# A change to a kernel

A Trainium2 kernel in raw Bass. Each change is traced through the code before it is run; then its result is given, and at the end why.

## The inputs

The reference program's inputs, by name, type and shape:

~~~text
L0_attn_a_x: float32 [4, 512, 128]
L0_attn_a_W: float32 [400, 128]
L0_attn_b_Wi: float32 [128, 128]
L0_attn_b_Wf: float32 [128, 128]
L0_attn_b_Wg: float32 [128, 128]
L0_attn_b_conv_i: float32 [128, 4]
L0_attn_b_conv_f: float32 [128, 4]
L0_attn_b_g_norm_weight: float32 [128]
L0_attn_b_Wo: float32 [128, 128]
L0_ffn_gate_w: float32 [8, 128]
L0_ffn_expert_bias: float32 [8]
L0_ffn_w1: float32 [8, 128, 352]
L0_ffn_w2: float32 [8, 352, 128]
L0_ffn_w3: float32 [8, 128, 352]
~~~

## The kernel

This version passes the check below. Parts that the changes do not touch are left out, as marked.

~~~python
from contextlib import ExitStack
import concourse.bass as bass
from concourse import mybir
F32 = mybir.dt.float32
BF16 = mybir.dt.bfloat16
I32 = mybir.dt.int32
U32 = mybir.dt.uint32
ALU = mybir.AluOpType
ACT = mybir.ActivationFunctionType
AX = mybir.AxisListType
ADD, SUB, MUL = ALU.add, ALU.subtract, ALU.mult
P = 128
B, T, C = 4, 512, 128
NT = B * T // P
TB = T // P
H, HS = 16, 8
VW = HS + 1
GH = 4
NG = H // GH
GROUPS = B * NG
# ... lines 21 to 23 left out
TOPK = 2
HT = NT // 2
JOBS = 23
# ... lines 27 to 32 left out
OFF = [(i, j) for i in range(1, TB) for j in range(i)]
PAIR = {ij: n for n, ij in enumerate(OFF + [(j, j) for j in range(TB)])}
NOFF = len(OFF)
UNITS = 10
PAIRS = UNITS // 2
def unit_plan():
    plan = []
    for r in range(0, GH, 2):
# ... lines 41 to 50 left out
def build(nc, x, W, Wi, Wf, Wg, conv_i, conv_f, gnw, Wo, gate_w, ebias, w1, w2, w3, out):
    x_rows = x.rearrange("b (t p) c -> p (b t) c", p=P)
    out_rows = out.rearrange("b (t p) c -> p (b t) c", p=P)
    xs_d = [nc.dram_tensor(f"scaled_rows{m}", [HT * TOPK * P, C], F32, kind="Internal").ap() for m in range(4)]
    parts_d = nc.dram_tensor("parts", [2, 2, H, 5, HS, T], BF16, kind="Internal").ap()
    gates_d = nc.dram_tensor("gates", [2, 2, H, 3, T], BF16, kind="Internal").ap()
    yr_d = [nc.dram_tensor(f"token_out{m}", [(HT * TOPK + JOBS) * P, C], F32, kind="Internal").ap() for m in range(4)]
    with ExitStack() as ctx:
        def sb(name, shape, dt=F32):
            return ctx.enter_context(nc.sbuf_tensor(name, shape, dt))
        def sem(name):
            return ctx.enter_context(nc.semaphore(name))
        ps = ctx.enter_context(nc.psum_tensor("ps", [P, 8, 512], F32))
        ident = sb("ident", [P, P])
        identb = sb("identb", [P, P], BF16)
# ... lines 66 to 68 left out
        onesb = sb("onesb", [P, P], BF16)
        negmask = sb("negmask", [P, TB, P], BF16)
# ... lines 71 to 74 left out
        zeros = sb("zeros", [P, C])
# ... lines 76 to 81 left out
        WT = sb("WT", [P, 3 * C + H])
        gwT = sb("gwT", [P, NE])
        xt = sb("xt", [P, NT, C])
        xh = sb("xh", [P, NT, C])
        xT = sb("xT", [P, NT * P])
        xs = xT[:, :].rearrange("p (i k c) -> p i k c", i=HT, k=TOPK)
# ... lines 88 to 105 left out
        own = {"dve": (nc.vector, s_dve), "act": (nc.scalar, s_act), "pool": (nc.gpsimd, s_pool)}
        def link(ins, who="dve"):
            count[who] += 1
            engine, done = own[who]
            ins.then_inc(done, 1)
            engine.wait_ge(done, count[who])
        def bc(ap, shape):
            return ap.to_broadcast(shape)
# ... lines 114 to 116 left out
        def batch(b):
            return slice(TB * b, TB * b + TB)
        def norm_stats_half(hf):
            v = nc.vector
            t = slice(HT * hf, HT * hf + HT)
# ... lines 122 to 128 left out
        def norm_root_half(hf):
            g = nc.gpsimd
            t = slice(HT * hf, HT * hf + HT)
            g.wait_ge(s_var, hf + 1)
            g.tensor_tensor(lnr[:, t], lnv[:, t], mhalf[:, :], ALU.pow).then_inc(s_std, 1)
        def norm_apply_half(hf):
            v = nc.vector
            v.wait_ge(s_std, hf + 1)
            for i in range(HT * hf, HT * hf + HT):
                v.tensor_scalar(xh[:, i, :], xt[:, i, :], mv[:, i, 0:1], lnr[:, i:i + 1], SUB, MUL).then_inc(s_norm, 1)
# ... lines 139 to 157 left out
        def norm_apply(n, b):
# ... lines 159 to 161 left out
            for i in range(TB * b, TB * b + TB):
                v.tensor_scalar(xh[:, i, :], xt[:, i, :], mv[:, i, 0:1], lnr[:, i:i + 1], SUB, MUL).then_inc(s_norm, 1)
        def turn_tensor(n, b, bank):
            pe = nc.tensor
            pe.wait_ge(s_norm, TB * (norm_number(n, b) + 1))
            for k in range(TB):
                ins = pe.transpose(ps[:, bank, P * k:P * k + P], xh[:, TB * b + k, :], ident[:, :])
            ins.then_inc(s_xTp, 1)
        def turn_scalar(n, b, bank):
            a = nc.scalar
            a.wait_ge(s_xTp, norm_number(n, b) + 1)
            stored = {1: hf_of(b), 2: 1 + hf_of(b), 3: 1 + hf_of(b)}.get(n, 0)
            if stored:
                a.wait_ge(s_xs, 32 * stored)
            a.activation(xT[:, 512 * b:512 * b + 512], ps[:, bank, :], ACT.Copy).then_inc(s_xT, 1)
        def hf_of(b):
            return b // 2
        L8 = sb("L8", [P, HT, NE])
        V8 = sb("V8", [P, HT, NE])
        Q8 = sb("Q8", [P, HT, NE])
        oh = sb("oh", [P, TOPK, HT, NE])
        m1 = sb("m1", [P, HT])
        m2 = sb("m2", [P, HT])
        wts = sb("wts", [P, TOPK, HT])
        chosen = sb("chosen", [P, HT, NE], BF16)
        totE = sb("totE", [P, NE, HT])
        cumE = sb("cumE", [P, NE, HT])
        base = sb("base", [P, HT, NE])
        tiles = sb("tiles", [P, NE])
        ends = sb("ends", [P, NE])
        first = sb("first", [P, NE])
        cmp16 = sb("cmp16", [P, NE, HT])
        cmpj = sb("cmpj", [P, JOBS, NE])
        Q16 = sb("Q16", [P, TOPK, HT, NE])
        slotf = sb("slotf", [P, TOPK, HT])
        sloti = sb("sloti", [P, TOPK, HT], I32)
        jobi = sb("jobi", [P, TOPK, HT], I32)
        jobof = sb("jobof", [P, TOPK, HT])
        lane = sb("lane", [P, TOPK, HT])
        injob = sb("injob", [P, TOPK * HT, JOBS], BF16)
        injobid = sb("injobid", [P, TOPK * HT, 2, JOBS], BF16)
        idf = sb("idf", [P, JOBS])
        padf = sb("padf", [P, JOBS])
        idh = sb("idh", [P, JOBS])
        id_in = sb("id_in", [P, 2, JOBS], U32)
        id_out = sb("id_out", [P, 2, JOBS], U32)
        jobf = sb("jobf", [P, JOBS])
        job_expert = sb("job_expert", [P, 2, JOBS], I32)
        room = sb("room", [P, (2 * B + B) * T])
        qk = room[:, 0:2 * B * T].rearrange("p (n b t) -> p n b t", n=2, b=B)
        GT = room[0:H, 2 * B * T:3 * B * T].rearrange("p (b t) -> p b t", b=B)
        w13 = room[:, 0:NE * 2 * HID].rearrange("p (e m h) -> p e m h", e=NE, m=2)
        room2 = sb("room2", [P, 2 * 3 * T])
        part = room2[:, :].bitcast(BF16).rearrange("p (a n k t) -> p a n k t", a=2, n=2, k=3)
        rest = sb("rest", [P, 2, T])
# ... lines 217 to 222 stand in the diff
        def asb(name, shape, dt=F32):
            return att.enter_context(nc.sbuf_tensor(name, shape, dt))
        QS = asb("QS", [102, 2, 8, T], BF16)
        KS = asb("KS", [102, 2, 8, T], BF16)
        PP = asb("PP", [P, 2, UNITS, 512])
        mx = asb("mx", [P, B, 2])
        mxa = asb("mxa", [P, B, 2])
        fs = asb("fs", [P, B])
        feps = asb("feps", [P, B])
        va = asb("va", [P, NT, H, VW])
        z = asb("z", [P, NT, H])
        az = asb("az", [P, NT, H])
        lg = asb("lg", [P, NT, H])
        Gt = asb("Gt", [P, B, TB, H])
        Ct = asb("Ct", [P, B, TB, H])
        dec = asb("dec", [P, B, NOFF, H])
        rowf = asb("rowf", [P, B, TB, H])
        gr = rest[0:H, 0, :]
        vp = asb("vp", [P, 2, NOFF, H, VW])
        A = asb("A", [P, 3, 1024])
        Wrows = A[:, 0, 0:3 * C].rearrange("p (n c) -> p n c", n=3)
        Wgr = A[0:H, 0, 3 * C:4 * C]
        gwr = A[0:NE, 0, 4 * C:5 * C]
        E = asb("E", [P, 4, 512])
        OT = asb("OT", [P, 7, P])
        tmp = asb("tmp", [P, 3, GH, VW])
        YS = asb("YS", [P, TB, H, VW])
        rn = asb("rn", [P, TB, H])
        s_wT = sem("s_wT")
        s_wTc = sem("s_wTc")
        s_qkp = sem("s_qkp")
        s_qk = sem("s_qk")
        s_vzp = sem("s_vzp")
        s_vz = sem("s_vz")
        s_l = sem("s_l")
        s_lg = sem("s_lg")
        s_gp = sem("s_gp")
        s_gt = sem("s_gt")
        s_dif = sem("s_dif")
        s_exp = sem("s_exp")
        s_gTp = sem("s_gTp")
        s_gT = sem("s_gT")
        s_mx = sem("s_mx")
        s_mxa = sem("s_mxa")
        s_fs = sem("s_fs")
        s_part = sem("s_part")
        s_gpart = sem("s_gpart")
        s_vp = sem("s_vp")
# ... lines 271 to 276 stand in the diff
        s_Q = sem("s_Q")
        s_D = sem("s_D")
        s_E = sem("s_E")
        s_PD = sem("s_PD")
        s_pv = sem("s_pv")
        s_Oo = sem("s_Oo")
        s_Od = sem("s_Od")
        s_OT = sem("s_OT")
        s_Y = sem("s_Y")
        s_xa = sem("s_xa")
# ... lines 287 to 293 stand in the diff
            for b in range(B):
                sp.dma_start(xt[:, TB * b:TB * b + TB, :], x_rows[:, TB * b:TB * b + TB, :]).then_inc(s_x, 16)
            sp.dma_start(Wrows[:, :, :], W[0:3 * C, :].rearrange("(n p) c -> p n c", p=P)).then_inc(s_w, 16)
            sp.dma_start(Wgr[:, :], W[3 * C:3 * C + H, :]).then_inc(s_w, 16)
            sp.dma_start(gwr[:, :], gate_w).then_inc(s_w, 16)
            sp.dma_start(ebt[:, :], ebias.partition_broadcast(P)).then_inc(s_eb, 16)
        def fill_sync():
            sp = nc.sync
            sp.wait_ge(s_const, 4)
# ... lines 303 to 310 stand in the diff
                sp.wait_ge(s_part, PARTS * (b + 1))
                if b >= 2:
                    sp.wait_ge(s_stack[0], STACKS * (b - 1))
                    sp.wait_ge(s_stack[1], STACKS * (b - 1))
                for which, pieces in ((0, 3), (1, 5)):
                    for k in range(pieces):
                        sp.dma_start(parts_d[b % 2, which, :, k, :, :], part[:, b % 2, which, k % 3, :]).then_inc(s_store, 16)
                sp.wait_ge(s_gpart, GPARTS * (b + 1))
                for n2 in range(2):
                    sp.dma_start(gates_d[b % 2, n2], gp[:, n2, :, :]).then_inc(s_store, 16)
# ... lines 321 to 336 stand in the diff
                link(g.memset(t[:], v), who="pool")
            def triangle(t, op, fill, base, pattern, cm):
                g.affine_select(out=t[:], in_=t[:], compare_op=op, fill=fill, base=base,
                                pattern=pattern, channel_multiplier=cm).then_inc(s_const, 1)
            part1(ident, 0.0)
            triangle(ident, ALU.not_equal, 1.0, 0, [[-1, P]], 1)
            part1(tri, 1.0)
            triangle(tri, ALU.is_ge, 0.0, 0, [[1, P]], -1)
            g.memset(zeros[:, :], 0.0).then_inc(s_const, 1)
            g.memset(onesb[:, :], 1.0).then_inc(s_const, 1)
            g.memset(ones[:, :], 1.0).then_inc(s_const, 1)
            g.memset(va[:, :, :, HS:VW], 1.0).then_inc(s_const, 1)
            link(g.memset(mhalf[:, :], -0.5), who="pool")
            norm_root_half(0)
            part1(identb, 0.0)
            triangle(identb, ALU.not_equal, 1.0, 0, [[-1, P]], 1)
            part1(negmask, 0.0)
            triangle(negmask, ALU.is_ge, NEG, 0, [[0, TB], [1, P]], -1)
            norm_root_half(1)
            bound_pool(0)
            part1(trib, 1.0)
            triangle(trib, ALU.is_ge, 0.0, -1, [[1, P]], -1)
            g.iota(iom8[:, :], [[1, NE]], base=-8, channel_multiplier=0, allow_small_or_imprecise_dtypes=True).then_inc(s_const, 1)
            g.iota(iojob[:, :], [[1, JOBS]], base=0, channel_multiplier=0, allow_small_or_imprecise_dtypes=True).then_inc(s_const, 1)
            g.iota(io128[:, :], [[P, HT]], base=0, channel_multiplier=0, allow_small_or_imprecise_dtypes=True).then_inc(s_const, 1)
            g.iota(iolane[:, :], [[1, P]], base=0, channel_multiplier=0, allow_small_or_imprecise_dtypes=True).then_inc(s_const, 1)
            g.iota(idhi[:, :], [[1, 1]], base=HT * TOPK, channel_multiplier=HT * TOPK, allow_small_or_imprecise_dtypes=True).then_inc(s_const, 1)
            g.iota(idpad[:, :], [[P, JOBS]], base=HT * TOPK * (P + 1), channel_multiplier=1, allow_small_or_imprecise_dtypes=True).then_inc(s_const, 1)
            g.iota(idlo[:, :, :], [[1, TOPK], [TOPK, HT]], base=0, channel_multiplier=0, allow_small_or_imprecise_dtypes=True).then_inc(s_const, 1)
            part1(carry1, 1.0)
            g.memset(carry1[:, :, 0:1], 0.0).then_inc(s_const, 1)
            for n in range(NOFF):
                decayed_pool(0, n)
            bound_pool(1)
        def bound_pool(hf):
            g = nc.gpsimd
            g.wait_ge(s_mx, 4 * (hf + 1))
            b2 = slice(2 * hf, 2 * hf + 2)
            g.partition_all_reduce(mxa[:, b2, :].rearrange("p b n -> p (b n)"), mx[:, b2, :].rearrange("p b n -> p (b n)"),
                                   P, bass.bass_isa.ReduceOp.max).then_inc(s_mxa, 1)
        def weights_tensor():
            pe = nc.tensor
            pe.wait_ge(s_const, 1)
            pe.wait_ge(s_w, 48)
            for n in range(3):
                pe.transpose(ps[:, 7, P * n:P * n + P], Wrows[:, n, :], ident[:, :])
            pe.transpose(ps[:, 7, 3 * P:3 * P + H], Wgr[:, :], ident[0:H, 0:H])
            pe.transpose(ps[:, 7, 3 * P + H:3 * P + H + NE], gwr[:, :], ident[0:NE, 0:NE]).then_inc(s_wT, 1)
        def proj_tensor(b):
# ... lines 386 to 392 left out
            for n in range(2):
                if b:
                    pe.wait_ge(s_qk, 2 * b - 1 + n)
                pe.matmul(ps[:, 2 + n, :], WT[:, C * n:C * n + C], xT[:, T * b:T * b + T],
# ... lines 397 to 399 left out
            for t in range(TB):
                i = TB * b + t
                ins = pe.matmul(ps[:, 4 + t // 2, 256 * (t % 2):256 * (t % 2) + C + H], xT[:, P * i:P * i + P],
                                WT[:, 2 * C:3 * C + H], start=True, stop=True)
            ins.then_inc(s_vzp, 1)
# ... lines 405 to 423 left out
        def proj_scalar(b):
            a = nc.scalar
            if b == 0:
                a.wait_ge(s_wT, 1)
                a.activation(WT[:, :], ps[:, 7, 0:3 * C + H], ACT.Copy).then_inc(s_wTc, 1)
                a.activation(gwT[:, :], ps[:, 7, 3 * C + H:3 * C + H + NE], ACT.Copy).then_inc(s_wTc, 1)
# ... lines 430 to 433 left out
            a.wait_ge(s_vzp, b + 1)
            a.wait_ge(s_const, 6)
            for t in range(0, TB, 2):
                i = TB * b + t
                src = ps[:, 4 + t // 2, :].rearrange("p (n c) -> p n c", n=2)
                for k in range(2):
                    a.activation(va[:, i + k, :, 0:HS], src[:, k, 0:C].rearrange("p (h d) -> p h d", h=H), ACT.Copy)
                a.activation(z[:, i:i + 2, :], src[:, :, C:C + H], ACT.Copy).then_inc(s_vz, 1)
        def gates_scalar(hf):
            a = nc.scalar
            t = slice(HT * hf, HT * hf + HT)
# ... lines 445 to 448 left out
        def decays_scalar(hf):
            a = nc.scalar
            b2 = slice(2 * hf, 2 * hf + 2)
# ... lines 452 to 454 left out
        def gates_vector(hf):
            v = nc.vector
            t = slice(HT * hf, HT * hf + HT)
            b2 = slice(2 * hf, 2 * hf + 2)
# ... lines 459 to 461 left out
            own, whole = (ps[:, 6, o:o + HT * H].rearrange("p (b t h) -> p b t h", b=2, t=TB) for o in (0, HT * H))
            v.tensor_copy(Gt[:, b2, 0, :], own[:, :, 0])
# ... lines 464 to 466 left out
            v.tensor_tensor(Gt[:, b2, 1:TB, :], Ct[:, b2, 1:TB, :], own[:, :, 1:TB], ADD).then_inc(s_gt, 1)
            v.wait_ge(s_gt, hf + 1)
            n = 0
            for i in range(1, TB):
                v.tensor_tensor(dec[:, b2, n:n + i, :], bc(Ct[:, b2, i:i + 1, :], [P, 2, i, H]), Gt[:, b2, 0:i, :], SUB)
# ... lines 472 to 483 left out
        def bound_scale_vector(hf):
            v = nc.vector
            b2 = slice(2 * hf, 2 * hf + 2)
# ... lines 487 to 493 left out
        def parts_vector(b, step):
            v = nc.vector
            pt = part[:, b % 2]
            done, gdone = PARTS * b, GPARTS * b
            if step == 0:
                if b >= 2:
                    v.wait_ge(s_store, STORES * (b - 1))
                v.tensor_scalar(qk[:, 0, b, :], qk[:, 0, b, :], fs[:, b:b + 1], None, MUL).then_inc(s_part, 1)
            elif step == 1:
                v.wait_ge(s_part, done + 1)
                for n in range(2):
                    v.tensor_copy(pt[:, n, 0, :], qk[:, n, b, :]).then_inc(s_part, 1)
            elif step == 2:
                v.wait_ge(s_part, done + 3)
                for n in range(2):
                    v.tensor_tensor(rest[:, n, :], qk[:, n, b, :], pt[:, n, 0, :], SUB).then_inc(s_part, 1)
            elif step == 3:
                v.wait_ge(s_part, done + 5)
                for n in range(2):
                    v.tensor_copy(pt[:, n, 1, :], rest[:, n, :]).then_inc(s_part, 1)
            elif step == 4:
                v.wait_ge(s_part, done + 7)
                for n in range(2):
                    v.tensor_tensor(pt[:, n, 2, :], rest[:, n, :], pt[:, n, 1, :], SUB).then_inc(s_part, 1)
            elif step == 5:
                if b:
                    v.wait_ge(s_store, STORES * b)
                v.wait_ge(s_gT, b + 1)
                v.tensor_copy(gp[:, 0, 0, :], GT[:, b, :]).then_inc(s_gpart, 1)
            elif step == 6:
                v.wait_ge(s_gpart, gdone + 1)
                v.tensor_tensor(gr[:, :], GT[:, b, :], gp[:, 0, 0, :], SUB).then_inc(s_gpart, 1)
            elif step == 7:
                v.wait_ge(s_gpart, gdone + 2)
                v.tensor_copy(gp[:, 0, 1, :], gr[:, :]).then_inc(s_gpart, 1)
            elif step == 8:
                v.wait_ge(s_gpart, gdone + 3)
                v.tensor_tensor(gp[:, 0, 2, :], gr[:, :], gp[:, 0, 1, :], SUB).then_inc(s_gpart, 1)
            elif step == 9:
                v.wait_ge(s_gpart, gdone + 4)
                v.tensor_scalar(gp[:, 1, :, :], gp[:, 0, :, :], -1.0, None, MUL).then_inc(s_gpart, 1)
        def decayed_pool(b, n):
            g = nc.gpsimd
            if n == 0:
                g.wait_ge(s_exp, 2 * (b // 2) + 2)
                g.wait_ge(s_vz, 2 * b + 2)
                if b >= 2:
                    g.wait_ge(s_pv, 2 * NG * (b - 1))
# ... lines 542 to 550 stand in the diff
            if 0 <= G < GROUPS and n == 0:
                stage(G)
        def heads_of(p):
            return [PLAN[u][1] for u in (2 * p, 2 * p + 1) if PLAN[u][0] == "diag"]
        def scores_tensor(G, p):
            pe = nc.tensor
            b, g = divmod(G, NG)
            n, half = 2 * b + g // 2, g % 2
            slot = n % 2
# ... lines 560 to 565 stand in the diff
                kind, r = PLAN[u]
# ... lines 567 to 574 stand in the diff
                elif kind == "far":
                    block(0, 384, r, 0, P)
                    ins = block(384, P, r, 2, 3 * P)
                else:
                    block(0, 256, r, 1, 2 * P)
                    ins = block(256, 256, r + 1, 1, 2 * P)
            ins.then_inc(s_S, 1)
            for r in heads_of(p):
                hh = GH * G + r
                if hh:
                    pe.wait_ge(s_E, hh)
# ... lines 586 to 620 stand in the diff
            bank = BK_DIA if part2 else BK_OFF
            for k in range(4) if part2 else range(3):
                ins = pe.transpose(ps[:, bank, P * k:P * k + P], OT[:, (3 if part2 else 0) + k, :], ident[:, :])
            ins.then_inc(s_OT, 1)
        def heads_tensor():
            pe = nc.tensor
            pe.wait_ge(s_gT, B)
            pe.wait_ge(s_vz, 2 * B)
# ... lines 629 to 639 stand in the diff
                if U in TAIL:
                    job_tensor(TAIL.index(U))
        def heads_vector():
            v = nc.vector
            v.wait_ge(s_vz, 2 * B)
            for k in (BK_OFF, BK_DIA):
                v.memset(ps[:, k, :], 0.0).then_inc(s_zb, 1)
            for U in range(LAST):
                if U < PAIRS * GROUPS:
                    v.wait_ge(s_S, U + 1)
                    if U >= 3:
                        v.wait_ge(s_Q, U - 2)
                    bank = BK_S + 2 * (U % 2)
                    v.tensor_scalar(A[:, U % 3, :].bitcast(I32), ps[:, bank:bank + 2, :].rearrange("p k t -> p (k t)").bitcast(I32),
                                    0x7fffffff, None, ALU.bitwise_and).then_inc(s_A, 1)
                at(U, AT_TURN_OFF, lambda G: combine_vector(G, False))
                at(U, AT_TURN_DIA, lambda G: combine_vector(G, True))
                b, k = divmod(U, PAIRS * NG)
                if b + 1 < B and k < 10:
                    parts_vector(b + 1, k)
                prepare_heads_vector(U)
                if U in TAIL:
                    job_vector(TAIL.index(U))
        def combine_vector(G, part2):
            v = nc.vector
            b, g = divmod(G, NG)
            v.wait_ge(s_OT, 2 * G + 1 + part2)
            turned = ps[:, BK_DIA if part2 else BK_OFF, :].rearrange("p (k r c) -> p k r c", r=GH, c=32)[:, :, :, 0:VW]
            hs = slice(GH * g, GH * g + GH)
            if not part2:
                v.tensor_tensor(tmp[:], turned[:, 0:3], bc(rowf[:, b, 1:TB, hs].unsqueeze(3), [P, 3, GH, VW]), MUL).then_inc(s_Y, 1)
                return
            v.wait_ge(s_Y, 2 * G + 1)
            link(v.tensor_copy(YS[:, 0, hs, :], turned[:, 0]))
            v.tensor_tensor(YS[:, 1:TB, hs, :], turned[:, 1:4], tmp[:], ADD).then_inc(s_Y, 1)
            v.wait_ge(s_Y, 2 * G + 2)
            if g == NG - 1:
                link(v.reciprocal(rn[:, :, :], YS[:, :, :, HS]))
                link(v.tensor_tensor(YS[:, :, :, 0:HS], YS[:, :, :, 0:HS], bc(rn[:, :, :].unsqueeze(3), [P, TB, H, HS]), MUL))
                xb = xt[:, TB * b:TB * b + TB, :].rearrange("p t (h d) -> p t h d", h=H)
                v.tensor_tensor(xb, xb, YS[:, :, :, 0:HS], ADD).then_inc(s_xa, 1)
                v.wait_ge(s_xa, b + 1)
        def square_scalar(G, p):
            a = nc.scalar
            U = PAIRS * G + p
            a.wait_ge(s_A, U + 1)
            if G >= 2 and p == 0:
                a.wait_ge(s_pv, 2 * (G - 1))
            a.activation(PP[:, G % 2, 2 * p:2 * p + 2, :].rearrange("p k t -> p (k t)"), A[:, U % 3, :], ACT.Square,
                         bias=feps[:, G // NG:G // NG + 1]).then_inc(s_Q, 1)
        def gate_scalar(G, r):
            a = nc.scalar
            hh = GH * G + r
            a.wait_ge(s_D, hh + 1)
            if hh >= 4:
                a.wait_ge(s_PD, hh - 3)
            a.activation(E[:, hh % 4, :], ps[:, BK_D, :], ACT.Exp).then_inc(s_E, 1)
        def take_sums_scalar(G, diagonal):
            a = nc.scalar
            a.wait_ge(s_pv, 2 * G + 1 + diagonal)
# ... lines 700 to 705 left out
        def heads_scalar():
            a = nc.scalar
            a.wait_ge(s_fs, 2)
            for U in range(LAST):
                prepare_heads_scalar(U, True)
                if U < PAIRS * GROUPS:
                    G, p = divmod(U, PAIRS)
# ... lines 713 to 715 left out
                at(U, AT_TAKE_OFF, lambda G: take_sums_scalar(G, False))
                at(U, AT_TAKE_DIA, lambda G: take_sums_scalar(G, True))
# ... lines 718 to 720 left out
        def heads_pool():
            g = nc.gpsimd
            for G in range(GROUPS):
                for r in range(GH):
                    u = PLAN.index(("diag", r))
                    hh = GH * G + r
                    g.wait_ge(s_E, hh + 1)
                    g.wait_ge(s_Q, PAIRS * G + u // 2 + 1)
                    w = PP[:, G % 2, u, :]
                    g.tensor_tensor(w, w, E[:, hh % 4, :], MUL).then_inc(s_PD, 1)
                    prepare_heads_pool(hh)
                    n = GH * (G % NG) + r - GH - 2
                    if 0 <= n < NOFF and G // NG + 1 < B:
                        decayed_pool(G // NG + 1, n)
# ... lines 735 to 738 left out
        ysb = sb("ysb", [P, OUTS, C])
        win = sb("win", [P, 3, C])
        wout = sb("wout", [P, C])
        gn = sb("gn", [P, 1])
        gnh = sb("gnh", [P, 1])
        cw = sb("cw", [P, 2, C, CONV_K])
        wtap = sb("wtap", [P, 2, CONV_K, C])
        yb = sb("yb", [P, 2, TB, TOPK, C])
        th = sb("th", [P, 2, T])
        fg = sb("fg", [P, 2, T])
        si = sb("si", [P, 2, T])
        sg = sb("sg", [P, 2, T])
        ui = sb("ui", [P, 2, T])
        rec = sb("rec", [P, 2, T])
        osq = sb("osq", [P, 2, T])
        og = sb("og", [P, 2, T])
        msq = sb("msq", [P, B, TB])
        rms = sb("rms", [P, B, TB])
        s_ww = sem("s_ww")
        s_lgp = sem("s_lgp")
        s_rd = sem("s_rd")
        s_re = sem("s_re")
        s_M = sem("s_M")
        s_rank = sem("s_rank")
        s_rk = sem("s_rk")
        s_scaled = sem("s_scaled")
        s_xs = sem("s_xs")
        s_in = sem("s_in")
        s_eq = sem("s_eq")
        s_wts = sem("s_wts")
        s_lane = sem("s_lane")
        s_idp = sem("s_idp")
        s_id = sem("s_id")
        s_job = sem("s_job")
        s_row = [sem(f"s_row{k}") for k in range(ROWS)]
        s_tp = sem("s_tp")
        s_t = sem("s_t")
        s_AB = sem("s_AB")
        s_silu = sem("s_silu")
        s_hid = sem("s_hid")
        s_yp = sem("s_yp")
        s_y = sem("s_y")
        s_ret = [sem(f"s_ret{k}") for k in range(OUTS)]
        s_back = [sem("s_back0"), sem("s_back1")]
        s_xm = sem("s_xm")
        s_wh = sem("s_wh")
        s_wtap = sem("s_wtap")
        s_gnh = sem("s_gnh")
        s_raw = sem("s_raw")
        s_th = sem("s_th")
        s_si = sem("s_si")
        s_sg = sem("s_sg")
        s_u = sem("s_u")
        s_rec = sem("s_rec")
        s_og = sem("s_og")
        s_sq = sem("s_sq")
        s_ho = sem("s_ho")
        s_ms = sem("s_ms")
        s_rt = sem("s_rt")
        s_xr = sem("s_xr")
        BK_A, BK_B, BK_R, BK_Y, BK_F, BK_I, BK_X = 0, 1, 3, 4, 5, 6, 7
# ... lines 800 to 806 stand in the diff
                    'ids': 17, 'experts': 18, 'taps': 19}
        IN_LATER = {'add x': (5, 6), 'stats x': (6, 7), 'apply x': (7, 8), 'turn x': (8, 9), 'project': (9, 10),
                    'sigmoids': (9, 10), 'recur': (9, 10), 'squares': (10, 11), 'finish': (10, 11), 'means': (10, 12), 'out': (11, 13),
                    'stats y': (12, 14), 'apply y': (13, 15), 'turn y': (14, 15),
                    'logits': 16, 'softmax': 17, 'exp': 17, 'top': 18, 'first': 18, 'second': 19, 'ranks': 19, 'weigh': 20,
                    'scale': (20, 21), 'slots': 20, 'spread': 21, 'lanes': (21, 22), 'number': 22, 'ids': 22, 'experts': 22}
        ADDS_IN_LAST = (6, 7)
        X_USES = [("turn", 1, 0), ("turn", 1, 1), ("logits", 0), ("ranks", 0), ("number", 0), ("turn", 1, 2), ("turn", 1, 3),
                  ("logits", 1), ("ranks", 1), ("number", 1)]
        for m in (1, 2):
            X_USES += [("turn", 2, 2 * m - 2), ("turn", 2, 2 * m - 1), ("means", 2 * m - 2), ("means", 2 * m - 1),
                       ("turn", 3, 2 * m - 2), ("turn", 3, 2 * m - 1), ("logits", m + 1), ("ranks", m + 1), ("number", m + 1)]
        def bank_x_tensor(*which):
            n = X_USES.index(which)
            if n == 0:
                return
            kind, k = X_USES[n - 1][0], X_USES[n - 1][-1]
            if kind == "turn":
                nc.tensor.wait_ge(s_xT, norm_number(*X_USES[n - 1][1:]) + 1)
            elif kind == "means":
                nc.tensor.wait_ge(s_ms, k + 1)
            else:
                nc.tensor.wait_ge({"logits": s_rd, "ranks": s_rk, "number": s_id}[kind], k + 1)
        def turn_x_tensor(n, b):
            bank_x_tensor("turn", n, b)
            turn_tensor(n, b, BK_X)
        def weights_sync():
            sp = nc.sync
            sp.wait_ge(s_part, PARTS * B)
            sp.wait_ge(s_gpart, GPARTS * B)
            sp.dma_start(w13[:, :, 0, 0:HID], w1.rearrange("e c h -> c e h")).then_inc(s_ww, 16)
            sp.dma_start(w13[:, :, 1, 0:HID], w3.rearrange("e c h -> c e h")).then_inc(s_ww, 16)
            sp.wait_ge(s_store, STORES * B)
            for k, (h0, hw) in enumerate(HC):
                sp.dma_start(w2s[0:hw, :, k, :], w2[:, h0:h0 + hw, :].rearrange("e p c -> p e c")).then_inc(s_ww, 16)
        def prepare_tensor(m, stage):
            pe = nc.tensor
            n, hf = 1 + 2 * (m // 2), m % 2
            if stage == "logits":
                pe.wait_ge(s_xT, norm_number(n, 2 * hf + 1) + 1)
                bank_x_tensor("logits", m)
                for i in range(HT):
                    ii = HT * hf + i
                    ins = pe.matmul(ps[:, BK_X, NE * i:NE * i + NE], xT[:, P * ii:P * ii + P], gwT[:, :], start=True, stop=True)
                ins.then_inc(s_lgp, 1)
            if stage == "ranks":
                pe.wait_ge(s_M, m + 1)
# ... lines 854 to 856 left out
                pe.matmul(ps[:, BK_X, 64:128], onesb[:, :], flat, start=True, stop=True).then_inc(s_rank, 1)
            if stage == "number":
                bank_x_tensor("number", m)
# ... lines 860 to 866 left out
        def prepare_scalar(m, stage):
# ... lines 868 to 871 left out
            if stage == "high":
                a.wait_ge(s_eq, m + 1)
                a.activation(injobid[:, :, 0, :], injob[:], ACT.Copy, scale=idhi[:, 0:1]).then_inc(s_in, 1)
        def scale_scalar(m, part2):
# ... lines 876 to 878 left out
            for i in range(TB * part2, TB * part2 + TB):
                for k in range(TOPK):
                    ins = a.activation(xs[:, i, k, :], xh[:, HT * hf + i, :], ACT.Copy, scale=wts[:, k, i:i + 1])
            ins.then_inc(s_scaled, 1)
        def prepare_vector(m, stage):
            v = nc.vector
            hf = m % 2
            def e8(ap):
                return bc(ap.unsqueeze(2), [P, HT, NE])
            def both(ap):
                return bc(ap.unsqueeze(1), [P, TOPK, HT, NE])
            def iom():
                return bc(iom8[:, :].unsqueeze(1), [P, HT, NE])
# ... lines 892 to 899 left out
            if stage == "top":
# ... lines 901 to 904 left out
                link(v.tensor_tensor(V8[:], L8[:], bc(ebt[:, :].unsqueeze(1), [P, HT, NE]), ADD))
# ... lines 906 to 921 left out
            if stage == "slots":
# ... lines 923 to 928 left out
                link(v.tensor_tensor(cmp16[:], bc(cumE[:, :, HT - 1:HT], [P, NE, HT]), bc(io128[:, :].unsqueeze(1), [P, NE, HT]), ALU.is_gt))
# ... lines 930 to 933 left out
                link(v.scalar_tensor_tensor(cumE[:], bc(first[:, :].unsqueeze(2), [P, NE, HT]), float(P), cumE[:], MUL, ADD))
                v.tensor_tensor(base[:], rank, cumE[:].rearrange("p e t -> p t e"), ADD).then_inc(s_rk, 1)
                v.wait_ge(s_rk, m + 1)
            if stage == "spread":
# ... lines 938 to 944 left out
                wide = [P, TOPK * HT, JOBS]
                v.tensor_tensor(injob[:], bc(iojob[:, :].unsqueeze(1), wide), bc(flat.unsqueeze(2), wide), ALU.is_equal).then_inc(s_eq, 1)
                v.wait_ge(s_eq, m + 1)
                v.tensor_tensor(injobid[:, :, 1, :], injob[:], bc(idlo[:].rearrange("p k t -> p (k t)").unsqueeze(2), wide), MUL).then_inc(s_in, 1)
            for k in range(TOPK):
# ... lines 950 to 952 left out
                v.tensor_tensor(inlane[:, HT * k:HT * k + HT, :], bc(iolane[:, :].unsqueeze(1), half),
                                bc(lane[:, k, :].unsqueeze(2), half), ALU.is_equal).then_inc(s_lane, 1)
            if stage == "ids":
# ... lines 956 to 962 left out
            if stage == "experts":
                link(v.tensor_tensor(cmpj[:], bc(iojob[:, :].unsqueeze(2), [P, JOBS, NE]), bc(ends[:, :].unsqueeze(1), [P, JOBS, NE]), ALU.is_ge))
# ... lines 965 to 967 left out
        VECTOR_STAGES = ("softmax", "top", "first", "second", "weigh", "slots", "spread", "lanes0", "lanes1", "ids", "experts")
        def prepare_heads_tensor(U):
# ... lines 970 to 972 left out
            for stage in ("logits", "ranks", "number"):
                if U == IN_HEADS[stage]:
                    prepare_tensor(0, stage)
        def prepare_heads_scalar(U, exp):
            if exp and U == IN_HEADS["exp"]:
                prepare_scalar(0, "exp")
            if exp and U == IN_HEADS["high"] + 1:
                prepare_scalar(0, "high")
# ... lines 981 to 995 left out
        def prepare_heads_pool(hh):
            if hh in ROOTS_IN_HEADS:
                norm_root(1, ROOTS_IN_HEADS[hh])
            if hh >= GROUPS * GH - ROWS + 1:
                gather_pool(hh - (GROUPS * GH - ROWS + 1))
# ... lines 1001 to 1070 left out
        experts = {}
        def load_expert(J):
            m, s = divmod(J, JOBS)
            experts[J] = nc.tensor.value_load(job_expert[0:1, m % 2, s:s + 1], min_val=0, max_val=NE - 1)
        def up_tensor(J):
# ... lines 1076 to 1080 left out
            e = experts[J]
# ... lines 1082 to 1090 left out
        def down_tensor(J):
# ... lines 1092 to 1094 left out
            e = experts[J]
# ... lines 1096 to 1098 left out
            for c, (h0, hw) in enumerate(HC):
# ... lines 1100 to 1102 left out
        def job_tensor(J):
            pe = nc.tensor
            m, s = divmod(J, JOBS)
            if J == 0:
                pe.wait_ge(s_ww, 16 * 5)
                pe.wait_ge(s_A, PAIRS * GROUPS)
                pe.wait_ge(s_E, GROUPS * GH)
# ... lines 1110 to 1121 left out
        def between_tensor(m, s):
            if m == 0:
                if s == IN_FIRST["turn"]:
                    turn_x_tensor(1, 3)
                at = IN_FIRST
            elif m < 3:
                at = IN_LATER
                for k in range(2):
                    b = 2 * m - 2 + k
                    if s == at["project"][k]:
                        project_tensor(b)
                for k in range(2):
                    b = 2 * m - 2 + k
                    if s == at["turn x"][k]:
                        turn_x_tensor(2, b)
                    if s == at["finish"][k]:
                        finish_tensor(b)
                    if s == at["turn y"][k]:
# ... lines 1140 to 1142 left out
            for stage in ("logits", "ranks", "number"):
                if s == at[stage]:
# ... lines 1145 to 1170 left out
        def between_scalar(m, s):
            if m == 0:
                at = IN_FIRST
                if s == at["turn"]:
                    turn_scalar(1, 3, BK_X)
            elif m < 3:
                at = IN_LATER
                for k in range(2):
                    b = 2 * m - 2 + k
                    if s == at["squares"][k]:
                        squares_scalar(b)
                for k in range(2):
                    b = 2 * m - 2 + k
                    if s == at["sigmoids"][k]:
                        sigmoids_scalar(b)
                    if s == at["turn x"][k]:
                        turn_scalar(2, b, BK_X)
                for k in range(2):
                    b = 2 * m - 2 + k
                    if s == at["turn y"][k]:
# ... lines 1191 to 1193 left out
            if s == at["exp"]:
                prepare_scalar(m + 1, "exp")
            for k in range(2):
                if s == at["scale"][k]:
                    scale_scalar(m + 1, k)
            if s == at["spread"]:
                prepare_scalar(m + 1, "high")
# ... lines 1201 to 1208 left out
        def job_vector(J):
            v = nc.vector
            m, s = divmod(J, JOBS)
            if J == 0:
                v.wait_ge(s_D, GROUPS * GH)
# ... lines 1214 to 1216 left out
        def between_vector(m, s):
            if m == 0:
                at = IN_FIRST
                if s == at["stats"]:
                    norm_stats(1, 3)
                if s == at["apply"]:
                    norm_apply(1, 3)
                if s == at["taps"]:
                    taps_vector()
            elif m < 3:
                at = IN_LATER
                for k in range(2):
                    b = 2 * m - 2 + k
                    if s == at["apply x"][k]:
                        norm_apply(2, b)
                    if s == at["add x"][k]:
                        add_vector(0, b)
                    if s == at["stats x"][k]:
                        norm_stats(2, b)
                    if s == at["recur"][k]:
                        recur_vector(b)
                for k in range(2):
                    b = 2 * m - 2 + k
                    if s == at["means"][k]:
                        means_vector(b)
                    if s == at["out"][k]:
                        output_vector(b)
                    if s == at["stats y"][k]:
                        norm_stats(3, b)
                    if s == at["apply y"][k]:
# ... lines 1247 to 1252 left out
            for stage in VECTOR_STAGES:
                place = at["lanes"][int(stage[-1])] if stage[:-1] == "lanes" else at[stage]
                if s == place:
                    prepare_vector(m + 1, stage)
        def rec_sync():
            sp = nc.sync
            sp.wait_ge(s_S, PAIRS * GROUPS)
            sp.wait_ge(s_D, GROUPS * GH)
            for k, w in enumerate((Wf, Wi, Wg)):
                sp.dma_start(win[:, k, :], w).then_inc(s_wh, 16)
            sp.dma_start(wout[:, :], Wo).then_inc(s_wh, 16)
            for k, w in enumerate((conv_f, conv_i)):
# ... lines 1265 to 1273 left out
        def project_tensor(b):
# ... lines 1275 to 1278 left out
            for k, bank in enumerate((BK_F, BK_I)):
# ... lines 1280 to 1283 left out
                for d in range(CONV_K):
                    ins = pe.matmul(ps[:, bank, d:T], wtap[:, k, CONV_K - 1 - d, :], xT[:, T * b:T * b + T - d],
# ... lines 1286 to 1288 left out
            pe.matmul(ps[:, BK_F, :], win[:, 2, :], xT[:, T * b:T * b + T], start=True, stop=True).then_inc(s_raw, 1)
# ... lines 1290 to 1337 left out
        def means_vector(b):
            v = nc.vector
            v.wait_ge(s_ho, b + 1)
            v.tensor_scalar(msq[:, b, :], ps[:, BK_X, 0:TB], 1.0 / C, LN_EPS, MUL, ADD).then_inc(s_ms, 1)
# ... lines 1342 to 1381 left out
        def _(sp):
            proj_sync()
            fill_sync()
            sp.wait_ge(s_fill, 64)
# ... lines 1386 to 1464 left out
def kernel(**inputs):
# ... lines 1466 to 1471 left out
    for name in _INS:
        a = _np.ascontiguousarray(inputs[name])
        arrays[f"in_{name}_dram"] = a
        args.append(nc.dram_tensor(f"in_{name}_dram", a.shape, _mybir.dt.from_np(a.dtype), kind="ExternalInput").ap())
    args.append(nc.dram_tensor("out_0_dram", (B, T, C), F32, kind="ExternalOutput").ap())
# ... lines 1477 to 1479 left out
~~~

## The check

Each version is built for the chip and then run in the instruction-level simulator with its race detector on. The run must end, and the outputs must be finite and agree with the reference within bounds. A version can fail by a data race, a semaphore race, a deadlock, NaN or inf, wrong values, a read of memory that it has not written, or a refusal by the build. The simulator fills memory that was never written with NaN and refuses most reads of bytes that still belong to an earlier tile.

## Change 1, to the kernel above

~~~diff
--- before.py
+++ after.py
@@ -217,6 +217,10 @@
         inlane = rest[:, :, :].rearrange("p n t -> p (n t)").bitcast(BF16).rearrange("p (r l) -> p r l", r=TOPK * HT)
         tiled = sb("tiled", [P, ROWS * C])
         rows = tiled[:, :].rearrange("p (n c) -> p n c", n=ROWS)
+        def gate_keys(G, pair):
+            own = slice(96, 102)
+            home = (xh[own, 3 * TB:4 * TB, :].rearrange("p i c -> p (i c)"), xT[own, 3 * T:4 * T]) if G % 2 else                 (tiled[own, 8 * C:12 * C], xT[own, 2 * T:3 * T])
+            return home[pair].bitcast(BF16).rearrange("p (h t) -> p h t", h=2)
         gp = tiled[0:H, :].bitcast(BF16).rearrange("h (n k t) -> h n k t", n=2, k=3)
         w2s = room2[:, 0:NE * len(HC) * C].rearrange("p (e k c) -> p e k c", e=NE, k=len(HC))
         att = ctx.enter_context(ExitStack())
@@ -271,6 +275,7 @@
         s_store = sem("s_store")
         s_stack = [sem("s_stack0"), sem("s_stack1")]
         s_fill = sem("s_fill")
+        s_keys = [sem("s_keys0"), sem("s_keys1")]
         s_zb = sem("s_zb")
         s_S = sem("s_S")
         s_A = sem("s_A")
@@ -287,7 +292,7 @@
         BK_S, BK_D, BK_OFF, BK_DIA, BK_T = 0, 4, 5, 6, 7
         NCONST = 17
         PARTS, GPARTS = 9, 5
-        STACKS = 16 * 8
+        STACKS = 16 * 7
         STORES = 16 * 10
         def proj_sync():
             sp = nc.sync
@@ -303,8 +308,28 @@
             for t in (QS, KS):
                 rows96 = t[72:96].rearrange("p s h t -> p (s h t)").bitcast(F32).rearrange("p (n c) -> p n c", c=C)
                 sp.dma_start(rows96, bc(zeros[0:24, :].unsqueeze(1), [24, rows96.shape[1], C])).then_inc(s_fill, 16)
-                gates = t[96:102].rearrange("p s h (n c) -> p (s h n) c", c=P)
-                sp.dma_start(gates, bc(onesb[0:6, :].unsqueeze(1), [6, gates.shape[1], P])).then_inc(s_fill, 16)
+            wide = KS[96:102].rearrange("p s h t -> p (s h t)").bitcast(F32).rearrange("p (n c) -> p n c", c=C)
+            sp.dma_start(wide, bc(zeros[0:6, :].unsqueeze(1), [6, wide.shape[1], C])).then_inc(s_fill, 16)
+            gates = QS[96:102].rearrange("p s h (n c) -> p (s h n) c", c=P)
+            sp.dma_start(gates, bc(onesb[0:6, :].unsqueeze(1), [6, gates.shape[1], P])).then_inc(s_fill, 16)
+            ones_sync(0, 0)
+        def ones_sync(G, pair):
+            gates = gate_keys(G, pair)[0:3].rearrange("p h (n c) -> p (h n) c", c=P)
+            nc.sync.dma_start(gates, bc(onesb[0:3, :].unsqueeze(1), [3, gates.shape[1], P])).then_inc(s_keys[G % 2], 16)
+        def keys_sync(G):
+            sp, b = nc.sync, G // NG
+            if G == 0:
+                sp.wait_ge(s_vzp, 3)
+                ones_sync(0, 1)
+            if G == 1:
+                sp.wait_ge(s_vzp, 4)
+                ones_sync(1, 0)
+                ones_sync(1, 1)
+            if G >= 2:
+                sp.wait_ge(s_D, GH * (G - 1))
+            for pair in range(2):
+                h = GH * (G % NG) + 2 * pair
+                sp.dma_start(gate_keys(G, pair)[3:6], gates_d[b % 2, 1, h:h + 2].rearrange("h k t -> k h t")).then_inc(s_keys[G % 2], 16)
         def stack_sync(n):
             sp, b, half, slot = nc.sync, n // 2, n % 2, n % 2
             if half == 0:
@@ -321,16 +346,16 @@
                 sp.wait_ge(s_store, STORES * (b + 1))
             if n >= 2:
                 sp.wait_ge(s_S, PAIRS * 2 * (n - 1))
+                sp.wait_ge(s_D, 8 * (n - 1))
             heads = slice(8 * half, 8 * half + 8)
             for k in range(3):
                 sp.dma_start(QS[24 * k:24 * k + 24, slot, :, :],
                              parts_d[b % 2, 0, heads, 0:3, :, :].rearrange("h k d t -> (k d) h t")).then_inc(s_stack[slot], 16)
                 sp.dma_start(KS[24 * k:24 * k + 24, slot, :, :],
                              parts_d[b % 2, 1, heads, k:k + 3, :, :].rearrange("h k d t -> (k d) h t")).then_inc(s_stack[slot], 16)
-            if n >= 2:
-                sp.wait_ge(s_D, 8 * (n - 1))
             sp.dma_start(QS[96:99, slot, :, :], gates_d[b % 2, 0, heads].rearrange("h k t -> k h t")).then_inc(s_stack[slot], 16)
-            sp.dma_start(KS[99:102, slot, :, :], gates_d[b % 2, 1, heads].rearrange("h k t -> k h t")).then_inc(s_stack[slot], 16)
+            keys_sync(2 * n)
+            keys_sync(2 * n + 1)
         def const_pool():
             g = nc.gpsimd
             def part1(t, v):
@@ -542,9 +567,9 @@
             j = OFF[n][1]
             g.tensor_tensor(vp[:, b % 2, n, :, :], va[:, TB * b + j, :, :],
                             bc(dec[:, b, n, :].unsqueeze(2), [P, H, VW]), MUL).then_inc(s_vp, 1)
-        AT_OFF, AT_DIA = PAIRS + 3, PAIRS + 4
-        AT_TAKE_OFF, AT_TAKE_DIA = PAIRS + 2, PAIRS + 3
-        AT_TURN_OFF, AT_TURN_DIA = 2 * PAIRS + 1, 2 * PAIRS + 2
+        AT_OFF, AT_DIA = (PAIRS + 1, PAIRS + 2, PAIRS + 3), (PAIRS + 4, PAIRS + 5)
+        AT_TAKE_OFF, AT_TAKE_DIA = PAIRS + 2, PAIRS + 4
+        AT_TURN_OFF, AT_TURN_DIA = 2 * PAIRS - 1, 2 * PAIRS + 2
         LAST = PAIRS * (GROUPS + 1) + 4
         def at(U, offset, stage):
             G, n = divmod(U - offset, PAIRS)
@@ -560,6 +585,8 @@
             U = PAIRS * G + p
             if p == 0 and half == 0:
                 pe.wait_ge(s_stack[slot], STACKS * (b + 1))
+            if p == 0:
+                pe.wait_ge(s_keys[G % 2], 16 * 2 * (G // 2 + 2))
             if U >= 2:
                 pe.wait_ge(s_A, U - 1)
             for u in (2 * p, 2 * p + 1):
@@ -567,8 +594,8 @@
                 bank = ps[:, BK_S + 2 * (U % 2) + u % 2, :]
                 def block(col, width, r, j, t0):
                     h = 4 * half + r
-                    return pe.matmul(bank[:, col:col + width], KS[0:96, slot, h, P * j:P * j + P],
-                                     QS[0:96, slot, h, t0:t0 + width], start=True, stop=True)
+                    return pe.matmul(bank[:, col:col + width], KS[:, slot, h, P * j:P * j + P],
+                                     QS[:, slot, h, t0:t0 + width], start=True, stop=True)
                 if kind == "diag":
                     for j in range(TB):
                         ins = block(P * j, P, r, j, P * j)
@@ -586,35 +613,40 @@
                 h = 4 * half + r
                 dst = ps[:, BK_D, :]
                 for j in range(TB):
-                    pe.matmul(dst[:, P * j:P * j + P], KS[96:102, slot, h, P * j:P * j + P], QS[96:102, slot, h, P * j:P * j + P],
+                    pe.matmul(dst[:, P * j:P * j + P], gate_keys(G, r // 2)[:, r % 2, P * j:P * j + P], QS[96:102, slot, h, P * j:P * j + P],
                               start=(j == 0), stop=False, skip_group_check=True)
                 pe.matmul(dst, identb[:, :], negmask[:, :, :].rearrange("p j t -> p (j t)"), start=False, stop=True,
                           skip_group_check=True).then_inc(s_D, 1)
-        def off_sums_tensor(G):
+        def off_sums_tensor(G, portion):
             pe = nc.tensor
             b, g = divmod(G, NG)
-            pe.wait_ge(s_vp, NOFF * (b + 1))
-            pe.wait_ge(s_Q, PAIRS * (G + 1))
-            if G:
-                pe.wait_ge(s_Y, 2 * G - 1)
-            for n, (i, j) in enumerate(OFF):
+            if portion == 0:
+                pe.wait_ge(s_vp, NOFF * (b + 1))
+                pe.wait_ge(s_Q, PAIRS * (G + 1))
+                if G:
+                    pe.wait_ge(s_Y, 2 * G - 1)
+            for n in range(2 * portion, 2 * portion + 2):
+                i, j = OFF[n]
                 for r in range(GH):
                     u, col = block_at(r, i, j)
                     ins = pe.matmul(ps[32 * r:32 * r + VW, BK_OFF, P * i:P * i + P], vp[:, b % 2, n, GH * g + r, :],
                                     PP[:, G % 2, u, col:col + P], start=(n == 0), stop=False, skip_group_check=True)
-            ins.then_inc(s_pv, 1)
-        def diagonal_sums_tensor(G):
+            if portion == 2:
+                ins.then_inc(s_pv, 1)
+        def diagonal_sums_tensor(G, portion):
             pe = nc.tensor
             b, g = divmod(G, NG)
-            pe.wait_ge(s_PD, GH * (G + 1))
-            if G:
-                pe.wait_ge(s_Y, 2 * G)
-            for j in range(TB):
+            if portion == 0:
+                pe.wait_ge(s_PD, GH * (G + 1))
+                if G:
+                    pe.wait_ge(s_Y, 2 * G)
+            for j in range(2 * portion, 2 * portion + 2):
                 for r in range(GH):
                     u, col = block_at(r, j, j)
                     ins = pe.matmul(ps[32 * r:32 * r + VW, BK_DIA, P * j:P * j + P], va[:, TB * b + j, GH * g + r, :],
                                     PP[:, G % 2, u, col:col + P], start=(j == 0), stop=False, skip_group_check=True)
-            ins.then_inc(s_pv, 1)
+            if portion == 1:
+                ins.then_inc(s_pv, 1)
         def turn_sums_tensor(G, part2):
             pe = nc.tensor
             pe.wait_ge(s_Od if part2 else s_Oo, G + 1)
@@ -629,11 +661,15 @@
             pe.wait_ge(s_zb, 2)
             pe.wait_ge(s_fill, 64)
             pe.wait_ge(s_const, 8)
+            for k in range(16):
+                pe.matmul(ps[:, BK_T, :], identb[:, :], negmask[:, :, :].rearrange("p j t -> p (j t)"), start=True, stop=True)
             for U in range(LAST):
                 if U < PAIRS * GROUPS:
                     scores_tensor(*divmod(U, PAIRS))
-                at(U, AT_OFF, off_sums_tensor)
-                at(U, AT_DIA, diagonal_sums_tensor)
+                for portion in range(3):
+                    at(U, AT_OFF[portion], lambda G: off_sums_tensor(G, portion))
+                for portion in range(2):
+                    at(U, AT_DIA[portion], lambda G: diagonal_sums_tensor(G, portion))
                 at(U, AT_TURN_OFF, lambda G: turn_sums_tensor(G, False))
                 at(U, AT_TURN_DIA, lambda G: turn_sums_tensor(G, True))
                 prepare_heads_tensor(U)
@@ -800,7 +836,7 @@
         TAIL = [81, 83, 85, 87]
         IN_HEADS = {'stats0': 28, 'apply0': 32, 'turn0': 34, 'stats1': 48, 'apply1': 51, 'turn1': 53, 'logits': 54,
                     'softmax': 55, 'exp': 56, 'top': 57, 'first': 58, 'second': 59, 'ranks': 60, 'weigh': 60, 'scale0': 61,
-                    'scale1': 62, 'slots': 61, 'spread': 62, 'high': 62, 'lanes0': 63, 'lanes1': 63, 'number': 64, 'ids': 65, 'experts': 66, 'stats2': 68, 'apply2': 72, 'turn2': 74}
+                    'scale1': 62, 'slots': 61, 'spread': 62, 'high': 62, 'lanes0': 63, 'lanes1': 63, 'number': 64, 'ids': 65, 'experts': 66, 'stats2': 68, 'apply2': 72, 'turn2': 77}
         ROOTS_IN_HEADS = {24: 0, 40: 1, 56: 2}
         IN_FIRST = {'stats': 4, 'apply': 5, 'turn': 6, 'logits': 7, 'softmax': 8, 'exp': 8, 'top': 9, 'first': 10, 'second': 11,
                     'ranks': 12, 'weigh': 12, 'scale': (12, 13), 'slots': 13, 'spread': 14, 'lanes': (15, 16), 'number': 17,
~~~

### Trace

1. Hunks in order.
 (a) `gate_keys(G, pair)`: bf16 views on partitions 96-101 of `xh`, `xT`, `tiled`.
 (b) New semaphores `s_keys[0..1]`.
 (c) `STACKS` goes from 16*8 to 16*7.
 (d) The fill of `KS[96:102]` becomes zeros and `QS[96:102]` stays ones; `ones_sync` and `keys_sync` are new.
 (e) In `stack_sync` the `s_D` wait moves up, the `KS[99:102]` load goes, and `keys_sync(2n)` and `keys_sync(2n+1)` are added.
 (f) `AT_*` offsets change and the sums are split into portions.
 (g) `scores_tensor` gains a `s_keys` wait and contracts 102 rows instead of 96.
 (h) The gate matmul reads `gate_keys`.
 (i) 16 warm-up matmuls write BK_T.
 (j) `turn2` moves from 74 to 77.

2. Shapes of the views. `xh` is [P, 16, 128], so `3*TB:4*TB` gives 4*128 = 512 fp32, that is 1024 bf16, which is h=2 by t=512. `xT[own, 3T:4T]` is 512 fp32. `tiled[own, 8C:12C]` is 512 fp32 if ROWS is at least 12. `gp` is `tiled[0:H, :]` viewed as n=2, k=3 and T bf16: 6*512 bf16 = 1536 fp32 = 12C, so ROWS is 12. Column 12C is in bounds. `gp` uses partitions 0-15, and the keys use 96-101, so they are disjoint.

3. Matmul operand partitions. KS and QS have 102 partitions and the score matmul starts at 0. The gate matmul has lhsT at 96..101 and rhs at 96..101, both with row start 96. These agree, and both are bf16.

4. Values of the scores. Rows 96-101 of KS are zero for both slots, since the fill spans `s h t`: 2*8*512 bf16 = 8192 bf16 = 4096 fp32 = 32 blocks of C. QS rows 96-98 hold gates, 99-101 ones. Zero times a finite value adds nothing. Does anything still write KS[96:102]? Only the removed line did. The fills count: two rows96, wide and gates give 4*16 = 64, matching `s_fill` 64. The source `zeros[0:6]` is fp32, as is the view, and `sp.wait_ge(s_const, 4)` precedes it. That count was chosen for ident, tri, zeros and onesb in that order: triangle, triangle, zeros, onesb are increments 1 to 4. It closes.

5. Gate product. Formerly the KS rows 96-98 were ones and 99-101 gates; the new keys rows 0-2 are ones from `ones_sync` and 3-5 come from `gates_d[b%2, 1, h:h+2]`. QS rows are gates then ones. The head h = 4*(G%4)+2*pair, with r//2 = pair and r%2 inside it; the same as 8*half + 4*(g%2) + r. For G=6, pair 1: h = 4*2+2 = 10; in scores, n=3, half as used in the code is G's parity 0, heads 8..15, r=2 gives 10. It agrees.

6. `s_keys` counts. Per parity: ones contribute 2*16 = 32, and each G of that parity contributes 32. For G=0: 32+32 = 64 = 16*2*(0+2). G=1: the same. G=2: 96 = 32*3. G=14: 32*(7+2) = 288; delivered 32+8*32 = 288. Can increments of the next key load mix with a wait? The load for G=2 is issued after `s_D >= 4*(2-1)` = 4. The wait for G=0 (64) stands in scores p=0 of G=0, which precedes all four gate matmuls on the tensor queue, so once `s_D` is 4 that wait has passed. For G=3 the wait is `s_D >= 8`, all of G=1. Generally G waits for GH*(G-1), the completion of G-2. Buffer reuse is ordered too.

7. Deadlock question: `keys_sync(2n+1)` waits for `s_D >= GH*2n`, all of group 2n-1, while `stack_sync(n)` begins with `s_D >= 8*(n-1)` and `s_S >= 10(n-1)`, groups up to 2n-3. `keys_sync(2n)` needs `s_D >= 4(2n-1)`, group 2n-2. For n=1, `keys_sync(2)` waits for group 0 and `keys_sync(3)` for group 1. Those need only stack 0 and keys 0 and 1, issued earlier. For n=2, the stack needs `parts_d` of b=1, stored at half 0 of n=2. `parts_vector(1, k)` runs at U 0-9 of vector; its steps need `s_store` 160 for step 5, that of b=0. With b=2, `parts_vector(2, 0)` at U=20 waits for `s_store >= STORES*1`; fine. Step 5 at U=25 waits for `STORES*2`, that is b=1 stores, issued in `stack_sync(2)`.

8. When is `stack_sync(2)` reached? After `keys_sync(3)`, `s_D >= 8`, group 1, which ends at U=9. Then the sync queue stores b=1 after `s_part >= 18` and `s_gpart >= 10`, reached on the vector queue at U=9. Stack 2 loads slot 0 and waits `s_D >= 8`. Scores of group 4 at U=20 need it. In time. Next, `stack_sync(3)` follows `keys_sync(5)`, `s_D >= 16`, group 3, U=19; slot 1 load then needs `s_S >= 20`. Group 6 at U=30. Then `stack_sync(4)` follows `keys_sync(7)`, `s_D >= 24`, group 5, U=29; it stores b=2 after vector U=29. Vector at U=25 needs b=1 stores, long done. Group 8 is at U=40. No cycle.

9. Stack wait: `if p == 0 and half == 0` waits STACKS*(b+1) on `s_stack[slot]`. Per stack: 6 loads plus QS gates is 7, so 16*7 matches. `s_stack` waits in the store path use `STACKS*(b-1)`, both slots. Consistent. QS[96:99] is now read by scores too, and slot reuse waits for `s_S >= 10(n-1)` and `s_D >= 8(n-1)`, covering all groups through 2(n-1)-1, the slot's last user n-2. Good.

10. Store overwriting `gates_d[b%2]`: a store at b>=2 must follow the reads of `gates_d[b-2]` by key loads, which now increment `s_keys`, not `s_stack`. The waits there are `s_stack[0/1] >= STACKS*(b-1)`, which no longer cover `gates_d[.., 1]`. For b=2, the store comes in `stack_sync(4)`; the readers are key loads for G=0..3. `keys_sync(7)` earlier waited `s_D >= 24`, i.e. groups 0..5 complete; group 3's gate matmuls followed the `s_keys` wait on PE. Thus those loads have landed and the order is transitive through `s_D`. Closed by `sp.wait_ge(s_D, GH * (G - 1))`. Reading `gates_d` of the same b after store: `sp.wait_ge(s_store, STORES * (b + 1))`, earlier in the queue.

11. Lifetime of the borrowed buffers. The `xT` region 2T:3T on 96-101 is batch 2 and 3T:4T is batch 3, last read by projection: `s_vzp` 3 and 4, incremented on the last v matmul of each batch. Matmuls complete in program order, so the q, k projections precede it. `ones_sync(0, 1)` writes xT batch 2 after `s_vzp >= 3`; `ones_sync(1, ...)` after 4. The `xh` batch 3 rows are read by transposes before the `xT` copy, covered by `s_vzp` 4. `ones_sync(0, 0)` writes `tiled` partitions 96-98 in `fill_sync`; no earlier user is printed. The key load covers [3:6], disjoint from the ones rows.

12. Do later users of these areas collide? `xT[:, 512b:]` is written by `turn_scalar(1, b)`: turn2 is b=2, now at U=77 (was 74), writing xT 2T:3T, that is the pair-1 key of even G. The last even group is G=14, whose heads run at U 70..74. Gate matmuls of G=14 are on PE by U=74 and are in order before the transpose at U=77, whose `s_xTp` the scalar copy awaits. So xT[2T:3T] is safe. turn0 and turn1 write T 0 and 1, not borrowed. Turn 3 is at `IN_FIRST` turn, in job 6, after `U` 80+; G=15 ends at U=79. `norm_apply(1, 3)` writes `xh` batch 3 in job 5 on vector; `job_vector` at J=0 waits `s_D, GROUPS * GH`, so all gate reads are over.

13. `xs` is `xT` viewed i=HT, k=2, c: 2048 fp32, the whole of xT per partition. `scale_scalar(0, part)` at U=61 and 62 writes `xs[:, i, k, :]`: part 0 covers i 0..3, columns 0..1023; part 1 covers i 4..7, columns 1024..2047, on all 128 partitions. That hits the pair-1 keys on partitions 96-101 (2T:4T) at U=62, while groups 12..15 still use them. But is `xs` the destination for m=0 in that form? The printed line is `ins = a.activation(xs[:, i, k, :], xh[:, HT * hf + i, :], ACT.Copy, ...)`, with lines 876 to 878 left out before it. Those three lines might hold waits or an alias.

14. Pursue: the logits for m=0 read xT batches 0, 1 at U=54; `stored = {1: hf_of(b), ...}`: for n=1, b=2, `a.wait_ge(s_xs, 32)`, so turn2 waits until the xs store of m=0 is read out. That confirms xs of m=0 spans xT 2T:3T before turn2. The name `xs` has one printed binding, over `xT[:, :]`. `IN_HEADS` has scale0 at 61 and scale1 at 62. Part 1 writes columns (i*2+k)*128, i=4: 1024 onward. Rows 96-101 are included.

15. Order and effect: at U=62 the tensor queue is in G=12 (U 60..64); its key for r=2,3 is in xT[96:102, 2T:3T], and G=13's in 3T:4T. The scalar writes are ordered by nothing after the gate reads of G=12..15: the only `s_D` link is `gate_scalar`, for heads already done. The ones rows, written once, are also destroyed, so groups 14 and 15 would multiply fp32 token bits as bf16 keys. The key DMA for G=14 (after `s_D` 52) also writes xT rows 99-101, which the xs store reads.

16. Remaining places. Portions: OFF has 6 entries, portions of 2 give 3; TB=4 gives 2. `AT_TAKE_OFF` U+7 against the last off portion at U+8 only shifts: scalar waits `s_pv`. `turn_sums` off at 9, dia portion 1 at 10; `s_pv` order off then dia holds. For the next group, off portion 0 at 5+6 = 11 waits `s_Y` 2G-1, from the turn at 9. Lambdas are called at once inside `at`. The warm-ups write BK_T, bank 7, after projection; inputs `identb`, `negmask` are covered by `s_const` 8.

17. Weighing: the unordered overwrite of xT partitions 96-101 by `scale_scalar(0, 1)` at U=62, against gate-matmul reads of groups 12-15 and key loads, is unsynchronised in the printed lines. Corrupt gates would also give wrong values, but the race detector meets the unordered accesses first. The forecast is a data race, with wrong values second.

Verdict before the run: it fails with a data race (chance of passing: 12 in 100).

### Result

The version failed with a data race.

~~~text
RaceCondition: Single-core race (core 0)
WRITE(xT) without proper synchronization with prior op WRITE(xT) that updates s_keys1 to 256, but this WRITE only waited on s_keys1 >= 224. The prior op is SDMA packets on HWDGE queue of SP (qSPDynamicHW) engines 0,1,2 (#132 on engine 0).
Prior Instruction I-226 :  SP DMACopy out=[dt.bfloat16@xT_set+408576:[[4096, 3], [512, 2], [1, 512]]] in=[dt.bfloat16@gates_set+82944:[[512, 3], [1536, 2], [1, 512]]] queue=qSPDynamicHW mode=Copy oob_is_err=True cce_op=AluOpType.bypass single_packet=False ant_dge_precooked=True  update:S[s_keys1]+=16
Current Instruction I-1813 : ACT Activation out=[dt.float32@xT_set+1536:[[2048, 128], [1, 128]]] in=[dt.float32@xh_set+768:[[2048, 128], [1, 128]], 0, dt.float32@wts_set+6:[[16, 128], [1, 1]], 0] func=ActivationFunctionType.Copy 
~~~

## Why change 1 failed

Another version passed the same check. Against the failing version (the hunks that bear on the fault; 4 others are left out):

~~~diff
--- before.py
+++ after.py
@@ -217,15 +217,17 @@
         inlane = rest[:, :, :].rearrange("p n t -> p (n t)").bitcast(BF16).rearrange("p (r l) -> p r l", r=TOPK * HT)
         tiled = sb("tiled", [P, ROWS * C])
         rows = tiled[:, :].rearrange("p (n c) -> p n c", n=ROWS)
-        def gate_keys(G, pair):
-            own = slice(96, 102)
-            home = (xh[own, 3 * TB:4 * TB, :].rearrange("p i c -> p (i c)"), xT[own, 3 * T:4 * T]) if G % 2 else                 (tiled[own, 8 * C:12 * C], xT[own, 2 * T:3 * T])
-            return home[pair].bitcast(BF16).rearrange("p (h t) -> p h t", h=2)
+        def gate_keys(G, r):
+            own, n = slice(96, 102), T // 2
+            free = xh[own, (2 + G % 2) * TB:(3 + G % 2) * TB, :].rearrange("p i c -> p (i c)")
+            other = (WT[own, 0:n], keys[own, :]) if G % 2 else (tiled[own, 8 * C:8 * C + n], tiled[own, 8 * C + n:12 * C])
+            return (free[:, 0:n], free[:, n:2 * n], *other)[r].bitcast(BF16)
         gp = tiled[0:H, :].bitcast(BF16).rearrange("h (n k t) -> h n k t", n=2, k=3)
         w2s = room2[:, 0:NE * len(HC) * C].rearrange("p (e k c) -> p e k c", e=NE, k=len(HC))
         att = ctx.enter_context(ExitStack())
         def asb(name, shape, dt=F32):
             return att.enter_context(nc.sbuf_tensor(name, shape, dt))
+        keys = asb("keys", [P, T // 2])
         QS = asb("QS", [102, 2, 8, T], BF16)
         KS = asb("KS", [102, 2, 8, T], BF16)
         PP = asb("PP", [P, 2, UNITS, 512])
~~~

The message names two writes of `xT`. I-226 starts at bf16 element 408576. A row holds 4096, so this is partition 99, column 3072, which is fp32 column 1536 = 3T: an odd-G `gate_keys(G, 1)[3:6]` load. On `s_keys1` the ones give 32 and each odd G adds 32, so 256 is G=13. I-1813 writes fp32 column 1536 on 128 partitions, reading `xh` at 768 and `wts` at 6: i=6, k=0 in `scale_scalar(0, 1)`, whose `xs` is all of `xT`. The scalar queue's waits cover only 224, the tensor wait at G=11; the wait for 256 stands at G=13, U=65, while `scale1` is 62.

The deciding rule is the message's: the later write must be ordered after the semaphore value of the earlier one. The Trainium skill's DMA page likewise makes the full completion increment the only proof that data landed.

The repair's `gate_keys` uses `xh`, `WT`, `tiled` and a new `keys`, none of it in `xT`: a cure. In the passing kernel the keys lay in `KS`, which `xs` does not alias.

A chip would be harmed (not run): the ones rows are written once, and scalar's U=62 precedes its square of U=70, which the tensor queue's scores of U=75 wait for through `s_A` and `s_Q`, so group 15 reads destroyed keys.

The trace in hindsight. Steps 13 to 15 decided it: `xs` spans all of `xT`, and part 1 writes columns 1024 onward, over both borrowed regions. Step 15 mainly argued from gate-matmul reads; the message's pair is the G=13 key load against the scalar write, which step 17 also covered with "key loads". Step 12's "So xT[2T:3T] is safe" holds against `turn2` alone and is overturned by step 13; Step 13 rested on left-out lines 876 to 878, which could have held a wait; the result settles that none there orders this pair. The wrong values named second are not run; the passing version keeps no keys in `xT`, so it lacks that fault.

To carry over. When a change parks long-lived data in a buffer thought idle, list every alias of that buffer, such as `xs` over `xT`, and check each alias's writes inside the whole span of the borrow, not only the buffer's own next writer.
